# A change to a kernel

A Trainium2 kernel in raw Bass. Each change is traced through the code before it is run; then its result is given, and at the end why.

## The inputs

From the reference program:

~~~python
kernel_name = 'mk_adj_preln_d2_adj_64_4e852f'
_drawn_inputs = setup_inputs
def setup_inputs(seed: int = 0):
    np.random.seed(seed)
    _w = jnp.asarray
    def _rec_inputs():
        import jax
        import jax.numpy as jnp
        _gk = jax.random.key(seed)
        x = -0.000929 + 1 * jax.random.normal(jax.random.fold_in(_gk, 1), (8192, 64), jnp.float32)
        _a = jax.random.bernoulli(jax.random.fold_in(_gk, 2), 0.000488281, (8192, 8192))
        _a = jnp.logical_or(_a, jnp.swapaxes(_a, -1, -2))
        _a = jnp.logical_or(_a, jnp.eye(8192, dtype=bool))
        adj = _a.astype(jnp.int32)
        return x, adj
    x, adj = _rec_inputs()
    def _L0_gnn_setup():
        import jax, jax.numpy as jnp
        import numpy as np
        N = 16384
        D = 64
        key = jax.random.key(seed)
        kx, ka = jax.random.split(key)
        x = jax.random.normal(kx, (N, D), dtype=jnp.float32)
        adj = jax.random.randint(ka, (N, N), 0, 2, dtype=jnp.int32)
        return {'x': x, 'adj': adj}
    _L0_gnn_all = _L0_gnn_setup()
    _L0_gnn_in = {k: v for k, v in _L0_gnn_all.items() if k in ()}
    del _L0_gnn_all
    def _L1_gnn_setup():
        import jax, jax.numpy as jnp
        import numpy as np
        N = 12288
        IN_C = 64
        OUT_C = 64
        NEG_INF = -1000000000.0
        key = jax.random.key(seed)
        k1, k2, k3, k4 = jax.random.split(key, 4)
        x = jax.random.normal(k1, (N, IN_C), dtype=jnp.float32)
        edge_index = jax.random.randint(k2, (N, N), 0, 2, dtype=jnp.int32)
        weight_w = jax.random.normal(k3, (IN_C, OUT_C), dtype=jnp.float32) * (1.0 / np.sqrt(IN_C))
        weight_a = jax.random.normal(k4, (2 * OUT_C, 1), dtype=jnp.float32) * (1.0 / np.sqrt(OUT_C))
        bias = jnp.zeros((OUT_C,), dtype=jnp.float32)
        return {'x': x, 'edge_index': edge_index, 'weight_w': weight_w, 'weight_a': weight_a, 'bias': bias}
    _L1_gnn_all = _L1_gnn_setup()
    _L1_gnn_in = {k: v for k, v in _L1_gnn_all.items() if k in ('weight_w', 'weight_a', 'bias', )}
    del _L1_gnn_all
    return {
        "x": x,
        "adj": adj,
        "L1_gnn_weight_w": _L1_gnn_in["weight_w"],
        "L1_gnn_weight_a": _L1_gnn_in["weight_a"],
        "L1_gnn_bias": _L1_gnn_in["bias"],
    }
def setup_inputs(seed=0):
    import zlib
    import numpy as np
    out = dict(_drawn_inputs(seed))
    spreads = {'L1_gnn_bias': (0.0, 0.405)}
    factors = {'L1_gnn_weight_a': 2.908}
    for name, (base, spread) in spreads.items():
        noise = np.random.default_rng([zlib.crc32(name.encode()), seed]).standard_normal(out[name].shape)
        drawn = base * np.exp(spread * noise) if base else spread * noise
        out[name] = jnp.asarray(drawn.astype(out[name].dtype))
    for name, factor in factors.items():
        out[name] = (out[name] * factor).astype(out[name].dtype)
    return out
~~~

## The kernel

This version passes the check below. Parts that the changes do not touch are left out, as marked.

~~~python
import concourse.bass as bass
import concourse.mybir as mybir
from contextlib import ExitStack
F32 = mybir.dt.float32
BF16 = mybir.dt.bfloat16
FP8 = mybir.dt.float8e4
I32 = mybir.dt.int32
I8 = mybir.dt.int8
U8 = mybir.dt.uint8
U16 = mybir.dt.uint16
U32 = mybir.dt.uint32
ALU = mybir.AluOpType
ACT = mybir.ActivationFunctionType
AXX = mybir.AxisListType.X
RMAX = bass.bass_isa.ReduceOp.max
def gnn_two_layers(
    nc: bass.Bass,
    x: bass.AP,
    adj: bass.AP,
    weight_w: bass.AP,
    weight_a: bass.AP,
    bias: bass.AP,
    out: bass.AP,
):
    N, D = x.shape
    P = 128
    T = N // P
    HALF = T // 2
    SUP = 4
    NS = T // SUP
# ... lines 31 to 35 left out
    NCH = T // CT
# ... lines 37 to 41 left out
    KB = 1024
    HEAD = 4
    def done(k):
        return k + HEAD
    ctx = ExitStack()
    with ctx:
        def sb(name, shape, dt):
            return ctx.enter_context(nc.sbuf_tensor(name, shape, dt))
        def sem(name):
            return ctx.enter_context(nc.semaphore(name))
        words = sb("words", [P, NS, T, SUP, W1 // 2], U32)
        g_flat = sb("gparts", [P, T * 2 * 3 * DE], BF16)
        gparts = g_flat[:, :].rearrange("p (t g c d) -> p t g c d", t=T, g=2, c=3)
        arena = sb("arena", [P, 88 * KB], U8)
        ident = sb("ident", [P, P], F32)
        ones = sb("ones", [P, P], F32)
        pack4 = sb("pack4", [P, W4], BF16)
        s_col = sb("s_col", [P, T], F32)
        d_col = sb("d_col", [P, T], F32)
        w_cat = sb("w_cat", [D, D + 2], F32)
        wh_mean = sb("wh_mean", [P, D], F32)
        bias_b = sb("bias_b", [P, D], F32)
        flag = sb("flag", [P, 1], I32)
        d_abs = sb("d_abs", [P, 2], F32)
        psum = ctx.enter_context(nc.psum_tensor("psum", [P, 8, 512], F32))
# ... lines 67 to 72 stand in the diff
        def region(lo, size, dt):
            return arena[:, lo:lo + size].bitcast(dt)
        QUART = N // 4
        adj_in = region(0, 32 * KB, I32).rearrange("p (s n) -> p s n", s=4)
        clamped_adj = region(32 * KB, 8 * KB, FP8).rearrange("p (s t i) -> p s t i", s=2, t=HALF)
        words4 = region(40 * KB, 4 * KB, U16).rearrange("p (s t w) -> p s t w", s=4, t=HALF)
        mask0 = region(44 * KB, 8 * KB, U8).rearrange("p (s t i) -> p s t i", s=2, t=HALF)
        h_parts = region(52 * KB, 24 * KB, BF16).rearrange("p (t c d) -> p t c d", t=T, c=3)
        any4 = region(76 * KB, HALF * W4 * 2, U32).rearrange("p (t w) -> p t w", t=HALF)
        l0_sum = region(77 * KB, 6 * D * 4, F32).rearrange("p (s c d) -> p s c d", s=2, c=3)
# ... lines 83 to 89 stand in the diff
        wh_sum = super_rows(86 * KB + 64)
        small = region(87 * KB + 64, 8 * SUP * 4, F32).rearrange("p (k b) -> p k b", k=8)
        s_row = sb("s_row_sb", [1, SUPW], F32)
        g_full = sb("g_full", [P, 2, SUP, DE], F32)
        w_t = region(87 * KB + 256, D * 4, F32)[0:D]
        a_two = region(87 * KB + 512, 8, F32)[0:D]
        exps = region(87 * KB + 576, 2 * SUP * 4, F32).rearrange("p (g b) -> p g b", g=2)
        early = g_flat[:, :].bitcast(F32)
# ... lines 98 to 104 stand in the diff
        sign = region(32 * KB, 8 * KB, I8).rearrange("p (s t i) -> p s t i", s=2, t=CT // 2)
        sums = region(52 * KB, SUP * 2 * DE * 4, F32).rearrange("p (b g d) -> p b g d", b=SUP, g=2)
        s_rows = region(40 * KB, 4 * KB, F32).rearrange("p (s i) -> p s i", s=2)
        x1_back = region(59 * KB, 2 * KB, F32).rearrange("p (s b d) -> p s b d", s=2, b=SUP)
        factors = region(61 * KB, 2 * T * 4, F32).rearrange("p (t g) -> p t g", g=2)
        partial_back = region(54 * KB + 256, SUP * 2 * DE * 4 * 2, F32).rearrange("p (s n) -> p s n", s=2)
        assert T0 + NE <= NS - 3 and NE % 2 == 0
        def unfilled(sup):
            return words[:, sup, :, :, :].rearrange("p t b w -> p (t b w)").bitcast(U8).rearrange(
                "p (t i) -> p t i", t=CT)
        pair_edges, pair_low = unfilled(NS - 3), unfilled(NS - 2)
        tail = early[:, (NS - 4) * SUP * 3 * DE:]
        pair_s = tail[:, 0:2 * 2 * P].rearrange("p (n i) -> p n i", n=2)
        tail = tail[:, 2 * 2 * P:]
        pair_acc = tail[:, 0:12 * DE].rearrange("p (n c d) -> p n c d", n=4, c=3)
        pair_sums = tail[:, 12 * DE:16 * DE].rearrange("p (n d) -> p n d", n=4)
        pair_sign = [unfilled(NS - 1).bitcast(I8), tail[:, 16 * DE:16 * DE + CT * 2 * P // 4].bitcast(I8).rearrange(
            "p (t i) -> p t i", t=CT)]
        z_all = early[:, 0:T * P].rearrange("p (t i) -> p t i", t=T)
        edges1 = region(0, 8 * KB, U8).rearrange("p (t i) -> p t i", t=T)
        wh_all = region(8 * KB, T * DE * 4, F32).rearrange("p (t d) -> p t d", t=T)
        s_rows_all = region(50 * KB, 32 * KB, F32)
        row_max = region(26 * KB, P * 4, F32)
        m_diag = region(27 * KB, P * 4, F32)
        m_cols = region(28 * KB, 4 * 4, F32)
        out1 = region(29 * KB, DE * 4, F32)
        tmp = region(30 * KB, T * 4, F32)
        x1_all = region(32 * KB, 16 * KB, F32).rearrange("p (t d) -> p t d", t=T)
# ... lines 133 to 139 stand in the diff
        s_sups = s_dram.rearrange("a (s i) -> s a i", i=SUPW)
        def wait_apart(eng, s, value):
            eng.wait_ge(s, value)
            eng.sem_inc(waited[eng.engine], 1)
        class Chain:
            def __init__(self, eng, s, wait=None):
                self.eng, self.sem, self.n = eng, s, 0
                self.wait = wait or (lambda e, s, value: e.wait_ge(s, value))
            def link(self, ins):
                ins.then_inc(self.sem, 1)
                self.n = self.n + 1
                self.wait(self.eng, self.sem, self.n)
        def inverse_root(link, inv, var, t):
            link(nc.vector.reciprocal(inv, inv))
            link(nc.vector.tensor_tensor(t, inv, inv, ALU.mult))
            link(nc.vector.tensor_tensor(t, t, var, ALU.mult))
            link(nc.vector.tensor_scalar(t, t, -0.5, 1.5, ALU.mult, ALU.add))
            link(nc.vector.tensor_tensor(inv, inv, t, ALU.mult))
        x_in = [sem("x_in0"), sem("x_in1")]
        adj_landed = [sem(f"adj_landed{k}") for k in range(4)]
        clamped, packed, evacuated = sem("clamped"), sem("packed"), sem("evacuated")
        unpacked, multiplied = sem("unpacked"), sem("multiplied")
        sum_copied, sum_added = sem("sum_copied"), sem("sum_added")
        consts_ready, v_chain, p_chain = sem("consts_ready"), sem("v_chain"), sem("p_chain")
        ln_v, ln_a = [sem("ln_v0"), sem("ln_v1")], [sem("ln_a0"), sem("ln_a1")]
        ln_mean, rest_ready = sem("ln_mean"), sem("rest_ready")
        h_ready = [sem("h_ready0"), sem("h_ready1")]
        w_in, wt_ready, wt_copied = sem("w_in"), sem("wt_ready"), sem("wt_copied")
        wa_ready, w_cat_ready = sem("wa_ready"), sem("w_cat_ready")
# ... lines 169 to 175 stand in the diff
        NB = SUP
        TURNS = T // NB
        def turns(eng, body, between=None):
            body(0)
            with eng.Fori(1, T0) as turn:
                body(turn)
            with eng.Fori(T0, T0 + NE) as turn:
                body(turn, [(turn - T0, j) for j in range(2)])
            if between:
                between()
            with eng.Fori(T0 + NE, TURNS - 1) as turn:
                body(turn)
            body(TURNS - 1)
        SIGN_AT, SPREAD_AT, SPLIT_AT = ((0, 1), (2, 3)), (0, 4), (2, 5)
        MULTIPLY_AT, COPY_AT, STORE_AT, ADD_AT = ((3, 4), (6, 7)), (4, 7), (6, 8), (2, 3)
        def first(turn):
            return isinstance(turn, int) and turn == 0
        def last_turn(turn):
            return isinstance(turn, int) and turn == TURNS - 1
        signs_ready, low_ready, masks_ready = sem("signs_ready"), sem("low_ready"), sem("masks_ready")
        chunk_done, first_copied, sums_ready = sem("chunk_done"), sem("first_copied"), sem("sums_ready")
        rows_out, out_done, l1_v = sem("rows_out"), sem("out_done"), sem("l1_v")
        edges_ready, biased = sem("edges_ready"), sem("biased")
        gen_v, gen_turned, gen_mdiag, gen_m = sem("gen_v"), sem("gen_turned"), sem("gen_mdiag"), sem("gen_m")
        gen_max, gen_z, gen_exp, gen_e, gen_sum = (
            sem("gen_max"), sem("gen_z"), sem("gen_exp"), sem("gen_e"), sem("gen_sum"))
        gen_rows = sem("gen_rows")
        s_in, x1_in = [sem("s_in0"), sem("s_in1")], [sem("x1_in0"), sem("x1_in1")]
        gen_in, factors_in, factors_ready = sem("gen_in"), sem("factors_in"), sem("factors_ready")
        pair_s_in, pair_signs, pair_edges_ready, pair_low_ready, pair_masks = (
            sem("pair_s_in"), sem("pair_signs"), sem("pair_edges"), sem("pair_low"), sem("pair_masks"))
        pair_done, pair_copied, pair_chain, pair_added, pair_stored = (
            sem("pair_done"), sem("pair_copied"), sem("pair_chain"), sem("pair_added"), sem("pair_stored"))
        partial_in, mean_taken = [sem("partial_in0"), sem("partial_in1")], sem("mean_taken")
# ... lines 210 to 232 left out
        def edges_of(dve, s, par, c, lo):
            v, slot = order(s, par, c, lo)
            dve.wait_ge(chunk_done, done(v + 1 - 2))
            w16 = words[:, s, c * CT:(c + 1) * CT, :, :].rearrange("p t b w -> p (t b w)").bitcast(
# ... lines 237 to 256 left out
        def multiply1(pe, s, par, h, lo):
            v, slot = order(s, par, h // 2, lo)
            wait_apart(pe, masks_ready, done(v * 2 + h % 2 + 1))
            for k in range(HC):
                tt = h * HC + k
                for b in range(SUP):
                    for g, m in ((0, edges), (1, low)):
                        last = nc.tensor.matmul(
# ... lines 265 to 267 left out
                            start=(tt == lo * CT and g == 0), stop=(tt == T - 1), skip_group_check=True)
            if h % 2 == 1:
                last.then_inc(chunk_done, 1)
        with nc.Block() as block:
            @block.sync
            def _(sp):
                for k in range(2):
                    sp.dma_start(x_all[:, k], x_rows[:, k * HALF:(k + 1) * HALF, :]).then_inc(x_in[k], 16)
                def body(turn, pairs=()):
# ... lines 277 to 283 left out
                    for m in range(4 * NB):
                        sp.wait_ge(clamped, done(turn * (4 * NB) + m + 1 - 4))
                        sp.dma_start(adj_in[:, m % 4, :],
                                     adj_rows[turn * NB + m // 4, :, (m % 4) * QUART:(m % 4 + 1) * QUART]
                                     ).then_inc(adj_landed[m % 4], 16)
                turns(sp, body)
                for s in range(2):
                    sp.wait_ge(unpacked, done(2 * T - 2 + 2 * s))
                    load_s(sp, s, s)
                sp.wait_ge(x1_stored, 16 * NS)
                sp.wait_ge(wh_stored, 16 * NS + 16)
                sp.wait_ge(s_stored, 16 * NS + 16)
            @block.vector
            def _(dve):
                for s in (clamped, unpacked, centred, wh_copied, low_ready, masks_ready, pair_low_ready):
                    dve.sem_inc(s, HEAD)
                chain = Chain(dve, v_chain)
                link = chain.link
                def norm_early(stage, k):
                    dst, square_k = h_all[:, k], sq_all[k]
                    mean, inv, var, t = (st_all[:, k, n, :] for n in range(4))
                    parts = h_parts[:, k * HALF:(k + 1) * HALF]
                    def over_d(v):
                        return v.unsqueeze(2).broadcast_to([P, HALF, D])
                    if stage == 0:
                        dve.wait_ge(x_in[k], 16)
                        link(nc.vector.tensor_reduce(out=mean, in_=x_all[:, k], axis=AXX, op=ALU.add))
                        if k == 0:
                            link(nc.vector.tensor_scalar(mean, mean, 1.0 / D, None, ALU.mult))
                            nc.vector.tensor_tensor(dst, x_all[:, k], over_d(mean), ALU.subtract).then_inc(ln_v[k], 1)
                        else:
                            nc.vector.tensor_scalar(mean, mean, 1.0 / D, None, ALU.mult).then_inc(ln_mean, 1)
                    elif stage == 1:
                        dve.wait_ge(ln_a[k], 1)
                        link(nc.vector.tensor_reduce(out=var, in_=square_k, axis=AXX, op=ALU.add))
                        nc.vector.tensor_scalar(var, var, 1.0 / D, EPS, ALU.mult, ALU.add).then_inc(ln_v[k], 1)
# ... lines 320 to 327 left out
                    else:
                        dve.wait_ge(ln_a[k], 4)
                        nc.vector.tensor_tensor(parts[:, :, 2, :], square_k, parts[:, :, 1, :], ALU.subtract
                                                ).then_inc(h_ready[k], 1)
                def clamp(turn, r):
                    n = turn * (2 * NB) + r
                    wait_apart(dve, packed, done(n + 1 - 2))
                    for q in range(2):
                        wait_apart(dve, adj_landed[2 * (r % 2) + q], (turn * NB + (r // 2 + 1)) * 16)
                        nc.vector.tensor_scalar(
                            clamped_adj[:, r % 2, q * HALF // 2:(q + 1) * HALF // 2, :].rearrange("p t i -> p (t i)"),
                            adj_in[:, 2 * (r % 2) + q, :],
                            0.0, 2.0, ALU.max, ALU.min, saturate=False).then_inc(clamped, 1)
                def unpack(turn, r):
                    n = turn * (2 * NB) + r
# ... lines 343 to 346 left out
                    m16 = mask0[:, r % 2, :, :].rearrange("p t i -> p (t i)").bitcast(U16).rearrange(
                        "p (t k w) -> p t k w", t=HALF, k=4)
# ... lines 349 to 359 left out
                    hs = slice((r % 2) * HALF, (r % 2 + 1) * HALF)
                    nc.vector.scalar_tensor_tensor(
                        out=words[:, turn, hs, r // 2, :],
# ... lines 363 to 368 left out
                def centre(sup):
                    dve.wait_ge(sum_added, done(sup * SUP + SUP))
                    dve.wait_ge(turned, done(sup))
                    dve.wait_ge(v_chain, chain.n)
                    link(nc.vector.tensor_reduce(out=mean, in_=x1_sup, axis=AXX, op=ALU.add))
                    link(nc.vector.tensor_scalar(mean, mean, 1.0 / D, None, ALU.mult))
                    nc.vector.tensor_tensor(h1, x1_sup, over_d(mean), ALU.subtract).then_inc(centred, 1)
                    dve.wait_ge(centred, done(sup + 1))
                    link(nc.vector.tensor_tensor(square, h1, h1, ALU.mult))
                    link(nc.vector.tensor_reduce(out=var, in_=square, axis=AXX, op=ALU.add))
                    nc.vector.tensor_scalar(var, var, 1.0 / D, EPS, ALU.mult, ALU.add).then_inc(var_ready, 1)
# ... lines 380 to 385 left out
                def take_wh(sup):
# ... lines 387 to 391 left out
                    nc.vector.tensor_copy(s_col[:, bass.ds(sup * SUP, SUP)], got[:, :, D])
                    nc.vector.tensor_copy(d_col[:, bass.ds(sup * SUP, SUP)], got[:, :, D + 1])
# ... lines 394 to 402 left out
                LINKS = 3 * 2 * NB + 4 + 5
                count = [0]
                def body(turn, pairs=()):
                    if not isinstance(turn, int):
                        chain.n = turn * LINKS + (count[0] - LINKS)
                    elif turn:
                        chain.n = count[0] + (TURNS - 2) * LINKS
                    for r in range(2 * NB):
                        if r < 2 * NB - 1:
                            if not (first(turn) and r == 0):
                                clamp(turn, r + 1)
                        elif not last_turn(turn):
                            clamp(turn + 1, 0)
                        unpack(turn, r)
                        if first(turn):
# ... lines 418 to 434 left out
                    if first(turn):
# ... lines 436 to 438 left out
                def spread_pair(sup, j):
                    dve.wait_ge(pair_done, done(sup * 2 + j))
                    e_view = e16.rearrange("p (t b m w) -> p t b m w", b=2, m=8, w=W1)
                    w_pair = words[:, sup, 0:CT, 2 * j:2 * j + 2, :].bitcast(U16)
# ... lines 443 to 462 left out
                centre(NS - 1)
                split(dve, 0, 0, 3, 1)
                scale(NS - 1)
                edges_of(dve, 0, 0, 2, 1)
                split(dve, 0, 0, 4, 1)
                take_wh(NS - 1)
                dve.wait_ge(wh_copied, done(NS))
                link(nc.vector.tensor_reduce(out=d_abs[:, 0:1], in_=d_col[:, :], axis=AXX, op=ALU.max,
                                             apply_absolute_value=True))
                dve.sem_inc(d_abs_ready, 1)
# ... lines 473 to 475 left out
                dve.wait_ge(g_built, done(NS))
                link(nc.vector.tensor_reduce(out=square[:, 0, :], in_=wh_sum.rearrange("p b d -> p d b"),
                                             axis=AXX, op=ALU.add))
                dve.sem_inc(mean_sum_ready, 1)
# ... lines 480 to 489 left out
            def _(pe):
                pe.wait_ge(consts_ready, 1)
                for s in (packed, multiplied, turned, projected, chunk_done, pair_done):
                    pe.sem_inc(s, HEAD)
                def pack(turn, r):
                    n = turn * (2 * NB) + r
                    pe.wait_ge(clamped, done(n * 2 + 2))
                    wait_apart(pe, evacuated, done(n + 1 - 2))
                    for t in range(HALF):
# ... lines 499 to 501 left out
                def multiply(turn, r):
                    n = turn * (2 * NB) + r
                    bank = 4 + (r // 2) % 2
                    if r % 2 == 0:
                        pe.wait_ge(sum_copied, done(turn * NB + r // 2 + 1 - 2))
                    wait_apart(pe, unpacked, done(n + 1))
                    m8 = mask0[:, r % 2, :, :].bitcast(FP8)
                    for t in range(HALF):
                        tt = (r % 2) * HALF + t
                        last = nc.tensor.matmul(psum[:, bank, 0:3 * D], m8[:, t, :],
                                                h_parts[:, tt, :, :].rearrange("p c d -> p (c d)"),
                                                start=(tt == 0), stop=(tt == T - 1))
# ... lines 514 to 551 left out
                def body(turn, pairs=()):
                    for r in range(2 * NB):
                        pair_products(pairs, r)
                        if r < 2 * NB - 1:
                            pack(turn, r + 1)
                        elif not last_turn(turn):
                            pack(turn + 1, 0)
                        if first(turn) and r < 2:
                            pe.wait_ge(h_ready[r], 1)
                        multiply(turn, r)
                        if first(turn):
# ... lines 563 to 578 left out
                multiply1(pe, 0, 0, 2, 1)
                turn_h(NS - 1)
                multiply1(pe, 0, 0, 3, 1)
                project(NS - 1)
                for h in range(4, 7):
                    multiply1(pe, 0, 0, h, 1)
                pe.wait_ge(s_copied, done(NS))
                pe.wait_ge(mean_sum_ready, 1)
                nc.tensor.matmul(psum[:, 6, 0:D], ones[:, :], square[:, 0, :], start=True, stop=True
                                 ).then_inc(mean_ready, 1)
                multiply1(pe, 0, 0, 7, 1)
                pe.wait_ge(mean_taken, 1)
                for h in range(2, 4):
                    multiply1(pe, 1, 1, h, 1)
            @block.scalar
            def _(act):
                for s in (evacuated, sum_copied, dev_ready, h1_t_ready, s_copied, exp_ready, signs_ready, first_copied,
                          pair_signs, pair_copied):
                    act.sem_inc(s, HEAD)
                act.sem_inc(s_stored, 16)
                act.sem_inc(wh_stored, 16)
                act.sem_inc(pair_stored, 16)
                act.dma_start(w_cat[:, 0:D], weight_w).then_inc(w_in, 16)
# ... lines 602 to 608 stand in the diff
                        act.wait_ge(rest_ready, 1)
                    else:
                        act.wait_ge(ln_v[k], stage + 1)
                    if stage == 0:
                        nc.scalar.activation(sq_all[k], h_all[:, k], ACT.Square).then_inc(ln_a[k], 1)
                    elif stage == 1:
                        nc.scalar.activation(st_all[:, k, 1, :], st_all[:, k, 2, :], ACT.Sqrt).then_inc(ln_a[k], 1)
                    elif stage == 2:
                        nc.scalar.activation(parts[:, :, 0, :], h_all[:, k], ACT.Copy).then_inc(ln_a[k], 1)
                    else:
                        nc.scalar.activation(parts[:, :, 1, :], sq_all[k], ACT.Copy).then_inc(ln_a[k], 1)
                def evacuate(turn, r):
                    n = turn * (2 * NB) + r
                    act.wait_ge(packed, done(n + 1))
                    act.wait_ge(unpacked, done(n + 1 - 4))
                    nc.scalar.activation(words4[:, r % 4, :, :].rearrange("p t w -> p (t w)"),
                                         psum[:, r % 2, :], ACT.Copy).then_inc(evacuated, 1)
                def copy_sum(turn, r):
                    b = turn * NB + r // 2
                    act.wait_ge(multiplied, done(turn * (2 * NB) + r + 1))
                    act.wait_ge(sum_added, done(b + 1 - 2))
                    nc.scalar.activation(l0_sum[:, (r // 2) % 2, :, :].rearrange("p c d -> p (c d)"),
                                         psum[:, 4 + (r // 2) % 2, 0:3 * D], ACT.Copy, scale=0.5
                                         ).then_inc(sum_copied, 1)
                def store_x1(sup):
                    act.wait_ge(sum_added, done(sup * SUP + SUP))
                    act.dma_start(x1_sups[sup], x1_sup).then_inc(x1_stored, 16)
# ... lines 636 to 664 left out
                        last.then_inc(pair_signs, 1)
                def copy_pair(sup, j):
                    u = sup * 2 + j
                    wait_apart(act, pair_done, done(u + 1))
                    wait_apart(act, pair_added, done(u))
                    nc.scalar.activation(pair_acc.rearrange("p (b g) c d -> p b (g c d)", b=2),
                                         psum[:, 2:4, 0:6 * DE], ACT.Copy).then_inc(pair_copied, 1)
                def store_pair(sup, j):
                    act.wait_ge(pair_added, done(sup * 2 + j + 1))
                    act.dma_start(partial_dram[sup][:, j * 4 * DE:(j + 1) * 4 * DE],
                                  pair_sums.rearrange("p n d -> p (n d)")).then_inc(pair_stored, 16)
                def body(turn, pairs=()):
                    sup = turn - 1
                    for r in range(2 * NB):
                        if r < 2 * NB - 1:
                            evacuate(turn, r + 1)
                        elif not last_turn(turn):
                            evacuate(turn + 1, 0)
                        pair_copies(pairs, r)
                        if first(turn) and r == 0:
                            for stage, k in ((2, 1), (3, 1)):
                                norm_early(stage, k)
                        if last_turn(turn) and r == 6:
# ... lines 688 to 696 stand in the diff
                            store_x1(sup)
                        elif r == 1:
                            root(sup)
                        elif r == 3:
                            copy_turned(sup)
                        elif r == 4:
                            copy_s(sup)
                        elif r == 5:
                            take_exps(sup)
                        pair_steps(pairs, r)
                    pair_steps(pairs, 2 * NB)
                def pair_copies(pairs, r):
                    for n, (sup, j) in enumerate(pairs):
                        if r == COPY_AT[n]:
                            copy_pair(sup, j)
                def pair_steps(pairs, r):
                    for n, (sup, j) in enumerate(pairs):
                        for half in range(2):
                            if r == SIGN_AT[n][half]:
                                sign_pair(pairs, n, half)
                        if r == STORE_AT[n]:
                            store_pair(sup, j)
# ... lines 719 to 724 left out
                store_x1(NS - 1)
                signs(act, 0, 0, 3, 1)
                root(NS - 1)
                signs(act, 0, 0, 4, 1)
                copy_turned(NS - 1)
                signs(act, 0, 0, 5, 1)
                copy_s(NS - 1)
                take_exps(NS - 1)
# ... lines 733 to 737 left out
            def _(pool):
                chain = Chain(pool, p_chain, wait_apart)
                link = chain.link
                pool.sem_inc(sum_added, HEAD)
                pool.sem_inc(g_built, HEAD)
                pool.sem_inc(pair_added, HEAD)
                link(nc.gpsimd.memset(pack4[:, :], 0.0))
                for k in range(4):
                    for e in range(2):
                        link(nc.gpsimd.affine_select(
                            out=pack4[:, :], in_=pack4[:, :], compare_op=ALU.not_equal,
                            fill=float(4 ** (k + 4 * e)), base=-(32 * k + e), pattern=[[-2, W4]],
                            channel_multiplier=1))
                pool.sem_inc(consts_ready, 1)
                nc.gpsimd.memset(wh_sum, 0.0)
                nc.gpsimd.memset(ones[:, :], 1.0)
                link(nc.gpsimd.memset(ident[:, :], 0.0))
                link(nc.gpsimd.affine_select(out=ident[:, :], in_=ident[:, :], compare_op=ALU.not_equal,
                                             fill=1.0, base=0, pattern=[[-1, P]], channel_multiplier=1))
                pool.sem_inc(consts_ready, 1)
                pool.wait_ge(x_in[1], 16)
                pool.wait_ge(ln_mean, 1)
                nc.gpsimd.tensor_tensor(h_all[:, 1], x_all[:, 1], st_all[:, 1, 0, :].unsqueeze(2).broadcast_to(
                    [P, HALF, D]), ALU.subtract).then_inc(ln_v[1], 1)
                early_parts = h_parts[:, 0:HALF]
                pool.wait_ge(ln_a[0], 3)
                nc.gpsimd.tensor_tensor(sq_all[0], h_all[:, 0], early_parts[:, :, 0, :], ALU.subtract
                                        ).then_inc(rest_ready, 1)
# ... lines 766 to 790 stand in the diff
                        last = nc.gpsimd.tensor_tensor(g_full[:, g], wh, exps[:, g, :].unsqueeze(2).broadcast_to(
                            [P, SUP, DE]), ALU.mult)
                    link(last)
                    gp = gparts[:, bass.ds(sup * SUP, SUP), :, :, :].rearrange("p t g c d -> p g t c d")
                    for c in range(2):
                        for g in range(2):
                            last = nc.gpsimd.tensor_copy(gp[:, g, :, c, :], g_full[:, g])
                        link(last)
                        for g in range(2):
                            to = g_full[:, g] if c == 0 else gp[:, g, :, 2, :]
                            last = nc.gpsimd.tensor_tensor(to, g_full[:, g], gp[:, g, :, c, :], ALU.subtract)
                        link(last)
                    nc.gpsimd.tensor_tensor(wh_sum, wh_sum, wh[:, :, 0:D], ALU.add).then_inc(g_built, 1)
                def add_pair(sup, j):
                    u = sup * 2 + j
                    pool.wait_ge(pair_copied, done(u + 1))
                    nc.gpsimd.tensor_tensor(pair_acc[:, :, 1, :], pair_acc[:, :, 1, :], pair_acc[:, :, 2, :], ALU.add
                                            ).then_inc(pair_chain, 1)
                    wait_apart(pool, pair_chain, u + 1)
                    wait_apart(pool, pair_stored, u * 16 + 16)
                    nc.gpsimd.tensor_tensor(pair_sums, pair_acc[:, :, 0, :], pair_acc[:, :, 1, :], ALU.add
                                            ).then_inc(pair_added, 1)
                def add_pairs(pairs, r):
                    for n, (sup, j) in enumerate(pairs):
                        if r == ADD_AT[n]:
# ... lines 816 to 829 stand in the diff
                        if r == (3 if last_turn(turn) else 2) and not first(turn):
                            build(turn - 1)
                    if first(turn):
                        count[0] = chain.n
                turns(pool, body, between)
                build(NS - 1)
                pool.wait_ge(d_abs_ready, 1)
                nc.gpsimd.partition_all_reduce(d_abs[:, 1:2], d_abs[:, 0:1], P, RMAX).then_inc(d_all_ready, 1)
        fin = sb("fin", [P, SUP, 3], F32)
        PAIRS1, PAIRS0 = (NE - 2) // 2, (NE + 1) // 2
        def lo_of(s):
            return int(s < NE)
        def superblocks(eng, body):
            with eng.Fori(0, PAIRS1) as pair:
                for par in range(2):
                    body(pair * 2 + par, par, 1, 1, 1)
            for s in range(2 * PAIRS1, 2 * PAIRS0):
                body(s, s % 2, lo_of(s), lo_of(s + 1), lo_of(s + 2))
            with eng.Fori(PAIRS0, NS // 2 - 1) as pair:
                for par in range(2):
                    body(pair * 2 + par, par, 0, 0, 0)
            body(NS - 2, 0, 0, 0, None)
        with nc.Block() as block:
            @block.sync
            def _(sp):
                general = sp.value_load(flag[0:1, 0:1], min_val=0, max_val=1)
                with sp.If(general == 0):
# ... lines 857 to 880 left out
                    with sp.Fori(PAIRS0, NS // 2 - 1) as pair:
                        for par in range(2):
                            rows(pair * 2 + par, par, 0)
                    for par in range(2):
                        rows(NS - 2 + par, par, 0, more=False)
                with sp.Else():
                    sp.dma_start(s_rows_all, s_dram.broadcast_to([P, N])).then_inc(gen_in, 16)
                    for k in range(NS):
# ... lines 889 to 891 left out
                    with sp.Fori(0, NS) as s:
                        sp.wait_ge(gen_rows, done(s * SUP + SUP))
                        sp.dma_start(out_rows[s], x1_all[:, bass.ds(s * SUP, SUP), :]).then_inc(out_done, 16)
                sp.wait_ge(out_done, 16 * NS)
            @block.scalar
            def _(act):
                general = act.value_load(flag[0:1, 0:1], min_val=0, max_val=1)
                with act.If(general == 0):
# ... lines 900 to 917 left out
                    copy_first(NS - 1, 1, 0)
                with act.Else():
                    with act.Fori(0, T) as b:
# ... lines 921 to 923 left out
            def _(dve):
                general = dve.value_load(flag[0:1, 0:1], min_val=0, max_val=1)
                with dve.If(general == 0):
                    dve.sem_inc(rows_out, HEAD)
                    dve.sem_inc(sums_ready, HEAD)
# ... lines 929 to 932 left out
                    def finish(s, par, lo):
                        count = [0]
                        def link(ins):
                            count[0] += 1
                            ins.then_inc(l1_v, 1)
                            dve.wait_ge(l1_v, (s * (STEPS + 1) if lo else s * STEPS + NE) + count[0])
                        src = psum[:, 4 * par:4 * par + SUP, 0:6 * DE].rearrange("p b (g c d) -> p b g c d", g=2, c=3)
                        dve.wait_ge(first_copied, done(s + 1))
                        for c in (1, 2):
                            for g in range(2):
                                last = nc.vector.tensor_tensor(sums[:, :, g, :], sums[:, :, g, :], src[:, :, g, c, :],
                                                               ALU.add)
                            link(last)
                        dve.sem_inc(sums_ready, 1)
                        if lo:
                            dve.wait_ge(partial_in[par], (s - par) * 8 + 16)
                            link(nc.vector.tensor_tensor(
                                sums.rearrange("p b g d -> p (b g d)"), sums.rearrange("p b g d -> p (b g d)"),
                                partial_back[:, par], ALU.add))
                        dve.wait_ge(factors_ready, 1)
                        for g in range(2):
                            last = nc.vector.tensor_tensor(
                                sums[:, :, g, :], sums[:, :, g, :],
                                factors[:, bass.ds(s * SUP, SUP), g].unsqueeze(2).broadcast_to([P, SUP, DE]), ALU.mult)
                        link(last)
                        num = sums[:, :, 0, :]
                        link(nc.vector.tensor_tensor(num, num, sums[:, :, 1, :], ALU.add))
                        link(nc.vector.tensor_scalar(fin[:, :, 0], num[:, :, D], 0.0, None, ALU.is_equal))
                        link(nc.vector.tensor_tensor(fin[:, :, 1], num[:, :, D], fin[:, :, 0], ALU.add))
# ... lines 962 to 965 left out
                        link(nc.vector.tensor_tensor(num[:, :, 0:D], num[:, :, 0:D], sums[:, :, 1, 0:D], ALU.add))
                        link(nc.vector.tensor_tensor(num[:, :, 0:D], num[:, :, 0:D],
                                                     fin[:, :, 2].unsqueeze(2).broadcast_to([P, SUP, D]), ALU.mult))
                        xb = x1_back[:, par]
                        dve.wait_ge(biased, s + 1)
                        link(nc.vector.tensor_tensor(xb, xb, num[:, :, 0:D], ALU.add))
                        dve.sem_inc(rows_out, 1)
# ... lines 973 to 981 left out
                    finish(NS - 1, 1, 0)
                with dve.Else():
                    dve.sem_inc(gen_rows, HEAD)
                    STEPS = 19
                    w_view = words[:, :, :, :, :]
                    dve.wait_ge(gen_in, (NS + 2) * 16)
                    nc.vector.memset(wh_all[:, :, D:DE], 1.0)
                    nc.vector.tensor_tensor(x1_all, x1_all, bias_b[:, :].unsqueeze(1).broadcast_to([P, T, D]),
                                            ALU.add).then_inc(gen_v, 1)
                    dve.wait_ge(gen_v, 1)
                    with dve.Fori(0, NS) as s:
                        for k in range(SUP):
                            b = s * SUP + k
                            count = [0]
                            def link(ins):
                                count[0] += 1
                                ins.then_inc(gen_v, 1)
                                wait_apart(dve, gen_v, b * STEPS + count[0] + 1)
# ... lines 1000 to 1005 left out
                            link(nc.vector.tensor_scalar(tmp, d_col[:, :], d_abs[:, 1:2], None, ALU.add))
                            link(nc.vector.tensor_tensor(z_all, e8, tmp.unsqueeze(2).broadcast_to([P, T, P]), ALU.mult))
                            link(nc.vector.tensor_reduce(out=row_max, in_=z_all.rearrange("p t i -> p i t"),
                                                         axis=AXX, op=ALU.max))
                            dve.sem_inc(gen_max, 1)
# ... lines 1011 to 1014 left out
                            link(nc.vector.tensor_tensor(m_cols[:, 0:1], m_cols[:, 0:1], s_col[:, bass.ds(b, 1)], ALU.add))
# ... lines 1016 to 1018 left out
                            dve.sem_inc(gen_mdiag, 1)
                            link(nc.vector.tensor_tensor(
                                z_all, s_rows_all[:, bass.ds(b * P, P)].unsqueeze(1).broadcast_to([P, T, P]),
                                d_col[:, :].unsqueeze(2).broadcast_to([P, T, P]), ALU.add))
# ... lines 1023 to 1025 left out
                            link(nc.vector.tensor_tensor(
                                z_all, z_all, psum[:, 1, 0:P].unsqueeze(1).broadcast_to([P, T, P]), ALU.subtract))
                            link(nc.vector.tensor_scalar(z_all, z_all, 0.0, None, ALU.min))
                            dve.sem_inc(gen_z, 1)
                            wait_apart(dve, gen_exp, b + 1)
                            link(nc.vector.tensor_tensor(z_all, z_all, e8, ALU.mult))
                            dve.sem_inc(gen_e, 1)
# ... lines 1033 to 1035 left out
                            link(nc.vector.scalar_tensor_tensor(out=out1[:, 0:D], in0=wh_mean[:, :], scalar=m_cols[:, 2:3],
                                                                in1=out1[:, 0:D], op0=ALU.mult, op1=ALU.add))
                            link(nc.vector.tensor_tensor(out1[:, D:DE], out1[:, D:DE], m_cols[:, 2:3], ALU.add))
                            link(nc.vector.reciprocal(m_cols[:, 3:4], out1[:, D:DE]))
                            xb = x1_all[:, b, :]
                            nc.vector.scalar_tensor_tensor(out=xb, in0=out1[:, 0:D], scalar=m_cols[:, 3:4], in1=xb,
                                                           op0=ALU.mult, op1=ALU.add).then_inc(gen_rows, 1)
                            assert count[0] == STEPS
            @block.tensor
            def _(pe):
# ... lines 1046 to 1055 left out
                with pe.Else():
                    with pe.Fori(0, T) as b:
# ... lines 1058 to 1062 left out
                        for t in range(T):
                            last = nc.tensor.matmul(psum[:, 2, 0:DE], z_all[:, t, :], wh_all[:, t, :],
                                                    start=(t == 0), stop=(t == T - 1))
                        last.then_inc(gen_sum, 1)
            @block.gpsimd
            def _(pool):
                general = pool.value_load(flag[0:1, 0:1], min_val=0, max_val=1)
                with pool.If(general == 0):
                    with pool.Fori(0, NS // 2) as pair:
                        for par in range(2):
                            s = pair * 2 + par
                            wait_apart(pool, x1_in[par], pair * 16 + 16)
                            xb = x1_back[:, par]
                            nc.gpsimd.tensor_tensor(xb, xb, bias_b[:, :].unsqueeze(1).broadcast_to([P, SUP, D]),
                                                    ALU.add).then_inc(biased, 1)
def kernel(x, adj, L1_gnn_weight_w, L1_gnn_weight_a, L1_gnn_bias):
# ... lines 1079 to 1083 left out
    for name, a in (("x", x), ("adj", adj), ("weight_w", L1_gnn_weight_w),
# ... lines 1085 to 1087 left out
        args.append(nc.dram_tensor(name, a.shape, mybir.dt.from_np(a.dtype), kind="ExternalInput").ap())
    args.append(nc.dram_tensor("out", x.shape, mybir.dt.float32, kind="ExternalOutput").ap())
# ... lines 1090 to 1092 left out
~~~

## The check

Each version is built for the chip and then run in the instruction-level simulator with its race detector on. The run must end, and the outputs must be finite and agree with the reference within bounds. A version can fail by a data race, a semaphore race, a deadlock, NaN or inf, wrong values, a read of memory that it has not written, or a refusal by the build. The simulator fills memory that was never written with NaN and refuses most reads of bytes that still belong to an earlier tile. The race detector takes semaphore waits and drains, with what follows from them, as order. Queue order serves between TensorE's matmuls and transposes, except in the row-tile case below; on another engine it does not order a compute instruction's write after an earlier compute instruction's read, whatever the distance. It also counts as data races, when nothing orders them, two engines on one PSUM bank and 32-partition quadrant, reads included; two matmuls from different row tiles of one tiling mode into one bank and quadrant; and two Pool instructions in which different Q7 cores both read or both write the same 16 partitions, the cores being counted from each operand's start partition. A wait on an engine's compute instruction covers its earlier compute instructions. Most reads of SBUF or PSUM bytes last written under another tensor's name are refused, padding included.

## Change 1, to the kernel above

~~~diff
--- before.py
+++ after.py
@@ -67,6 +67,7 @@
         x1_dram = nc.dram_tensor("x1_rows", [NS, P, SUP * D], F32, kind="Internal").ap()
         wh_dram = nc.dram_tensor("wh_rows", [NS, P, SUP * D], F32, kind="Internal").ap()
         partial_dram = nc.dram_tensor("partial_sums", [NE, P, SUP * 2 * DE], F32, kind="Internal").ap()
+        base_dram = nc.dram_tensor("base_rows", [T, P, D], F32, kind="Internal").ap()
         s_dram = nc.dram_tensor("s_row", [1, N], F32, kind="Internal").ap()
         waited = {e.engine: sem(f"waited_{n}") for n, e in
                   (("act", nc.scalar), ("dve", nc.vector), ("pe", nc.tensor), ("pool", nc.gpsimd))}
@@ -83,7 +84,7 @@
         SD = SUP * D * 4
         def super_rows(lo):
             return region(lo, SD, F32).rearrange("p (b d) -> p b d", b=SUP)
-        x_sup, x1_sup = super_rows(79 * KB), super_rows(80 * KB)
+        base_sup, x1_sup = super_rows(79 * KB), super_rows(80 * KB)
         h1, square = super_rows(81 * KB), super_rows(82 * KB)
         h1_t = region(83 * KB, 2 * KB, F32)[0:D]
         wh = region(85 * KB, SUP * DE * 4, F32).rearrange("p (b d) -> p b d", b=SUP)
@@ -98,7 +99,9 @@
         HD = HALF * D
         x_all = early[:, 0:2 * HD].rearrange("p (k t d) -> p k t d", k=2, t=HALF)
         h_all = early[:, 2 * HD:4 * HD].rearrange("p (k t d) -> p k t d", k=2, t=HALF)
-        sq_all = [early[:, 4 * HD:5 * HD].rearrange("p (t d) -> p t d", t=HALF), x_all[:, 0]]
+        sq_all = [early[:, 4 * HD:5 * HD].rearrange("p (t d) -> p t d", t=HALF),
+                  words[:, NS - 2:NS, :, :, :].rearrange("p s t b w -> p (s t b w)").bitcast(F32).rearrange(
+                      "p (t d) -> p t d", t=HALF)]
         st_all = early[:, 5 * HD:5 * HD + 8 * HALF].rearrange("p (h k t) -> p h k t", h=2, k=4)
         edges = region(0, 16 * KB, U8).rearrange("p (s t i) -> p s t i", s=2, t=CT)
         low = region(16 * KB, 16 * KB, U8).rearrange("p (s t i) -> p s t i", s=2, t=CT)
@@ -133,7 +136,6 @@
         x_rows = x.rearrange("(t q) d -> q t d", q=P)
         out_rows = out.rearrange("(s b q) d -> s q b d", q=P, b=SUP)
         adj_rows = adj.rearrange("(b q) j -> b q j", q=P)
-        x_sups = x.rearrange("(s b q) d -> s q b d", q=P, b=SUP)
         x1_sups = x1_dram.rearrange("s q (b d) -> s q b d", b=SUP)
         wh_sups = wh_dram.rearrange("s q (b d) -> s q b d", b=SUP)
         s_pairs = s_dram.rearrange("a (s j i) -> s j a i", j=2, i=2 * P)
@@ -169,7 +171,8 @@
         centred, var_ready, dev_ready, h1_ready = sem("centred"), sem("var_ready"), sem("dev_ready"), sem("h1_ready")
         turned, h1_t_ready, projected = sem("turned"), sem("h1_t_ready"), sem("projected")
         s_copied, wh_copied, exp_ready, g_built = sem("s_copied"), sem("wh_copied"), sem("exp_ready"), sem("g_built")
-        x_landed, base_built = sem("x_landed"), sem("base_built")
+        base_ready, base_stored = [sem("base_ready0"), sem("base_ready1")], sem("base_stored")
+        base_in = [sem(f"base_in{b}") for b in range(SUP)]
         x1_stored, wh_stored, s_stored = sem("x1_stored"), sem("wh_stored"), sem("s_stored")
         d_abs_ready, d_all_ready, mean_sum_ready, mean_ready = (
             sem("d_abs_ready"), sem("d_all_ready"), sem("mean_sum_ready"), sem("mean_ready"))
@@ -602,7 +605,13 @@
                 with nc.allow_non_contiguous_dma(reason="128 numbers"):
                     act.dma_start(a_two, weight_a.rearrange("(k o) c -> o (k c)", k=2)).then_inc(w_in, 16)
                 act.dma_start(bias_b[:, :], bias.rearrange("(a d) -> a d", a=1).broadcast_to([P, D])).then_inc(w_in, 16)
-                act.dma_start(x_sup, x_sups[0]).then_inc(x_landed, 16)
+                def store_base():
+                    for k in range(2):
+                        act.wait_ge(base_ready[k], 1)
+                        act.dma_start(base_dram[k * HALF:(k + 1) * HALF].rearrange("t q d -> q t d"), x_all[:, k]
+                                      ).then_inc(base_stored, 16)
+                def load_base(turn, b):
+                    act.dma_start(base_sup[:, b, :], base_dram[turn * NB + b]).then_inc(base_in[b], 16)
                 def norm_early(stage, k):
                     parts = h_parts[:, k * HALF:(k + 1) * HALF]
                     if stage == 3 and k == 0:
@@ -688,9 +697,14 @@
                             signs(act, 0, 0, 2, 1)
                         if r % 2 == 1:
                             copy_sum(turn, r)
-                        if r == 6 and not last_turn(turn):
-                            act.wait_ge(base_built, turn + 1)
-                            act.dma_start(x_sup, x_sups[turn + 1]).then_inc(x_landed, 16)
+                        if first(turn) and r == 1:
+                            store_base()
+                        if first(turn) and r == 3:
+                            act.wait_ge(base_stored, 32)
+                        if r == 1 and not first(turn):
+                            load_base(turn, NB - 1)
+                        if r in (3, 5, 7) and not last_turn(turn):
+                            load_base(turn + 1, r // 2 - 1)
                         if first(turn):
                             continue
                         if r == 0:
@@ -766,25 +780,24 @@
                 pool.wait_ge(ln_a[0], 4)
                 nc.gpsimd.tensor_tensor(early_parts[:, :, 2, :], sq_all[0], early_parts[:, :, 1, :], ALU.subtract
                                         ).then_inc(h_ready[0], 1)
-                pool.wait_ge(h_ready[0], 1)
-                pool.wait_ge(h_ready[1], 1)
-                def base(turn):
-                    wait_apart(pool, x_landed, turn * 16 + 16)
-                    if not first(turn):
-                        pool.wait_ge(centred, done(turn))
-                        wait_apart(pool, x1_stored, turn * 16)
-                    hp = h_parts[:, bass.ds(turn * SUP, SUP), :, :]
-                    for c in range(3):
-                        ins = nc.gpsimd.tensor_tensor(x1_sup, x_sup if c == 0 else x1_sup, hp[:, :, c, :], ALU.add)
-                        link(ins)
-                    pool.sem_inc(base_built, 1)
+                for k in range(2):
+                    pool.wait_ge(h_ready[k], 1)
+                    nc.gpsimd.tensor_tensor(x_all[:, k], x_all[:, k], h_all[:, k], ALU.add).then_inc(base_ready[k], 1)
+                pool.wait_ge(base_ready[0], 1)
                 def add_sum(turn, r):
                     pool.wait_ge(sum_copied, done(turn * NB + r + 1))
                     a = l0_sum[:, r % 2, :, :]
                     link(nc.gpsimd.tensor_tensor(a[:, 1, :], a[:, 1, :], a[:, 2, :], ALU.add))
                     link(nc.gpsimd.tensor_tensor(a[:, 0, :], a[:, 0, :], a[:, 1, :], ALU.add))
-                    xb = x1_sup[:, r, :]
-                    nc.gpsimd.tensor_tensor(xb, xb, a[:, 0, :], ALU.add).then_inc(sum_added, 1)
+                    if first(turn):
+                        base = x_all[:, 0, r, :]
+                    else:
+                        if r == 0:
+                            pool.wait_ge(centred, done(turn))
+                            wait_apart(pool, x1_stored, turn * 16)
+                        wait_apart(pool, base_in[r], turn * 16)
+                        base = base_sup[:, r, :]
+                    nc.gpsimd.tensor_tensor(x1_sup[:, r, :], base, a[:, 0, :], ALU.add).then_inc(sum_added, 1)
                 def build(sup):
                     pool.wait_ge(exp_ready, done(sup + 1))
                     for g in range(2):
@@ -816,14 +829,13 @@
                             add_pair(sup, j)
                 def between():
                     pool.wait_ge(pair_stored, 2 * NE * 16 + 16)
-                LINKS = 3 + 2 * NB + 5
+                LINKS = 2 * NB + 5
                 count = [0]
                 def body(turn, pairs=()):
                     if not isinstance(turn, int):
                         chain.n = turn * LINKS + (count[0] - LINKS)
                     elif turn:
                         chain.n = count[0] + (TURNS - 2) * LINKS
-                    base(turn)
                     for r in range(NB):
                         add_sum(turn, r)
                         add_pairs(pairs, r)
~~~

### Trace

1. The diff, hunk by hunk.
- Hunk 1 adds DRAM tensor `base_dram` [T=64, P, D=64].
- Hunk 2 renames `x_sup` (arena 79 KB, 1 KB) to `base_sup`.
- Hunk 3 moves `sq_all[1]` from `x_all[:, 0]` to `words[:, NS-2:NS]`.
- Hunk 4 drops `x_sups`.
- Hunk 5 replaces `x_landed`, `base_built` by `base_ready[2]`, `base_stored`, `base_in[4]`.
- Hunk 6 adds `store_base` and `load_base` on ScalarE.
- Hunk 7 places them: store at turn 0 r=1, wait at r=3, loads at r=3,5,7 for turn+1 and at r=1 for b=3.
- Hunk 8 has Pool form x+h in place in `x_all`, and `add_sum` take its base from `x_all` (turn 0) or `base_sup`.
- Hunk 9 changes `LINKS` and drops `base(turn)`.

2. Does `sq_all[1]` fit? It needs 32*64*4 = 8192 bytes. With `pair_low` and `pair_sign[0]` each one superblock of `words`, and `edges` 16 KB for two chunks, a superblock is 4096 bytes, so two give 8192. ScalarE's `activation(sq_all[k], h_all[:, k], ACT.Square)` writes it before VectorE's reduce, which waits `ln_a[k], 1`. Superblocks 14 and 15 get other data only in pair turns and in turns 14 and 15, after `h_ready[1]` has gated `multiply`. This closes.

3. Is the in-place sum safe? Pool runs `x_all[:, k] += h_all[:, k]` after `h_ready[k]`. For k=0, `h_ready[0]` follows `ln_a[0] >= 4`, which follows `ln_v[0]`, VectorE's subtract that read `x_all[:, 0]`. For k=1 the old reader is Pool's own subtract; its completion gives `ln_v[1]`, ScalarE waits for that, VectorE waits `ln_a[1], 4`, and Pool waits `h_ready[1]`. `sq_all[1]` no longer lies over `x_all[:, 0]`, so x survives. The scaling of `h_all` is in lines left out, but the split `h_all - parts0` shows that it holds h. All operands are SBUF and start at partition 0, legal for Pool.

4. Can `gparts` destroy `x_all` too early? `build(0)` writes the first 3120 bytes of `g_flat` in turn 1. It waits `exp_ready, done(1)`, raised by ScalarE's `take_exps(0)` at turn 1 r=5, after ScalarE's `act.wait_ge(base_stored, 32)` at turn 0 r=3. Both stores have landed by then. Turn 0's Pool reads of `x_all[:, 0, r]` end in `sum_added`, which `centre(0)` needs ahead of the exps. This closes too.

5. Do the first trips stall? ScalarE at turn 0 r=1 runs `copy_sum(0, 1)`, then waits `base_ready[0]` and `[1]`. Pool needs only `h_ready` for these; `h_ready[1]` needs ScalarE's stages (2,1) and (3,1), issued at r=0. No cycle. Pool's own `wait_ge(base_ready[0], 1)` precedes turn 0's reads. DRAM rows are loaded only after `base_stored` reaches 32, the total of both stores.

6. Chain count: `add_sum` links 2 times, four times a turn = 8. `build` links 1 + 2*2 = 5. The new `LINKS = 2*NB + 5` = 13 agrees. Turn 0 has 8 links and sets `count[0]`, and turn t starts at `count[0] + (t-1)*13`.

7. Load counts. For b=0,1,2, turn t's load is issued in turn t-1 at r=3,5,7; `r // 2 - 1` gives 0,1,2. For b=3 it is issued in turn t at r=1. Each `base_in[b]` totals 16t, and Pool waits `base_in[r], turn * 16`. Turn 1: 16; turn 7: 112; turn 15: 240, with turn 15 issuing only b=3. The totals agree.

8. What keeps a load from overwriting a row Pool still reads? Start with b=3. At turn t r=0, `store_x1(t-1)` waits `sum_added, done(sup * SUP + SUP)` = done(4t), so block 4t-1, the last reader of `base_sup[:, 3]`, is finished. The load at r=1 is ordered.

9. Now b=0, turn 0 r=3: `load_base(1, 0)`. Turn 0 read `x_all`, so `base_sup` has no reader yet. Closed for that turn only.

10. Turn 1 r=3: `load_base(2, 0)` writes `base_sup[:, 0, :]`. Its previous reader is Pool's `add_sum(1, 0)`, block 4, whose completion brings `sum_added` to done(5). Just before, ScalarE ran `copy_sum(1, 3)`: b = 4 + 1 = 5, with `act.wait_ge(sum_added, done(b + 1 - 2))` = done(4). That covers blocks 0 to 3, not block 4. `store_x1(0)` at r=0 is also done(4). The copy wait protects `l0_sum`, which has two slots, so it lags two blocks; the load needs a lag of one.

11. Is block 4's add reached another way? `copy_sum(1, 3)` waits `multiplied, done(12)`. TensorE `multiply(1, 2)` waits `sum_copied, done(4)`, a ScalarE signal, plus `unpacked`. VectorE's `centre(0)` waits `sum_added, done(4)`. `evacuate(1, 4)` waits `packed` and `unpacked`. Pool's later signal in turn 1 is `g_built` from `build(0)`, behind `exp_ready`, which ScalarE raises only at r=5; so it cannot have been awaited at r=3. `waited[pool]` has no visible waiter. Parts of `root` and of VectorE's body are left out; no printed line carries done(5) to ScalarE before r=3.

12. Middle trip, turn 7: r=3 needs done(29) and has done(28). r=5 writes row 1 and needs done(30), while `copy_sum` gives done(29). r=7 writes row 2 and needs done(31), while `copy_sum` gives done(30). In a pair turn, `store_pair` at r=6 waits for an add Pool issued after row 2's sum, so r=7 may be covered there; r=3 is not, since `copy_pair` first waits at r=4 and for the previous turn's pair. Turn 15 loads no row 0.

13. The same gap touches `base_in[0]`: Pool's wait for 16 in turn 1 has no order before the second load's increments. The Trainium skill on DMA warns that two DMAs sharing one semaphore can satisfy a wait early (why a DMA increments its semaphore by 16). That is a semaphore race by the same missing edge. The DMA's data write into `base_sup` precedes its increments, so the overlap on data is met first. With real timing Pool's small add likely finishes long before r=3, so values would probably be right; the race detector asks for order, not elapsed time.

14. Weighing. The early sum, the aliasing, the chain count and the DRAM round trip all close. The write-after-read on `base_sup[:, 0, :]` between ScalarE's DMA at turn 1 r=3 and Pool's `add_sum(1, 0)` has no visible edge on any schedule. The semaphore race on `base_in[0]` ranks second. The forecast is a data race; the remaining doubt is an ordering in the lines left out.

Verdict before the run: it fails with a data race (chance of passing: 10 in 100).

### Result

The version failed with a data race.

~~~text
RaceCondition: Single-core race (core 0)
WRITE(arena) without proper synchronization with prior op READ(arena) which is Pool instruction #38, but this WRITE is only synchronized with Pool instructions through #35. The current op is SDMA packets on HWDGE queue of Activation (qActDynamicHW) engines 0,1,2,3,4,5,6,7,8,9,10,11,12,13,14,15 (#10 on engine 0).
Prior Instruction I-7087 :  PL TensorTensor out=[dt.float32@arena_set+20480:[[22528, 128], [1, 64]]] in=[dt.float32@arena_set+20224:[[22528, 128], [1, 64]], dt.float32@arena_set+19712:[[22528, 128], [1, 64]]] op=AluOpType.add  update:S[sum_added]++1
Current Instruction I-6328 : ACT DMACopy out=[dt.float32@arena_set+20224:[[22528, 128], [1, 64]], R64[Activation_bcreg0_lo:Activation_bcreg0_hi]] in=[dt.float32@base_rows_set:R[Activation_tmp_6326][[64, 128], [1, 64]], R64[Activation_bcreg0_lo:Activation_bcreg0_hi]] queue=qActDynamicHW mode=Copy oob_is_err=True cce_op=AluOpType.bypass single_packet=False ant_dge_precooked=True  update:S[base_in0]+=16
~~~

## Trying a fix

Step 10 found this. The READ at `arena` +20224 (79 KB, `base_sup` row 0) is Pool #38, the `sum_added` add; `base_in0` names `load_base(..., 0)`. Coverage through #35 stops before that block's two links and add. `load_base` must itself wait for its row's last reader.

~~~diff
--- before.py
+++ after.py
@@ -612,4 +612,5 @@
                                       ).then_inc(base_stored, 16)
                 def load_base(turn, b):
+                    act.wait_ge(sum_added, done(turn * NB + b + 1 - NB))
                     act.dma_start(base_sup[:, b, :], base_dram[turn * NB + b]).then_inc(base_in[b], 16)
                 def norm_early(stage, k):
~~~

Loading row b for turn t now waits for block 4(t-1)+b, covering all four rows and ordering each `base_in` increment after Pool's previous wait. Each awaited add needs a `copy_sum` already issued two steps earlier and precedes `build`'s wait for `exp_ready`, so no cycle appears. Row 3's wait repeats `store_x1`'s. The main risk is another fault hidden so far, perhaps around the moved `sq_all[1]` in omitted lines. Chance of passing: 85 in 100.

The patched version passed the check.

The run confirms that the waits in `load_base` remove the reported race without a deadlock; the patched version was not run on a chip. The patch cures the fault. Turn 0's three waits order more than needed, since `base_sup` has no reader yet, and row 3's wait adds no order to that of `store_x1`. The forecast's "precedes `build`'s wait" is false for row 3: that add follows `build(turn - 1)`, whose `exp_ready` ScalarE raised before the load.

## Why change 1 failed

The rule is the check's: a semaphore wait or a drain, with what follows from them, must order a DMA's write after a compute instruction's read. The Trainium skill's architecture overview also calls unsynchronised access to the same memory a real hazard. Before the change, ScalarE waited `base_built, turn + 1` before it reloaded `x_sup`. Whether a chip would overwrite the row in time is unclear (not run): Pool's row 0 add also waits for `centred`, whose place in VectorE's turn is left out.

The trace in hindsight. The forecast was right, and step 10 decided it. Step 3 is incomplete: "the old reader is Pool's own subtract" omits VectorE's `tensor_reduce` over `x_all[:, 1]`, which Pool's `ln_mean` wait orders. Step 13's "Pool's small add likely finishes long before r=3" is a guess that leaves out the `centred` wait. Its second fault, the semaphore race on `base_in[0]`, was not reported. The patched version lacks it, because the next row 0 load waits for the add that follows Pool's `base_in` wait. Step 11's doubt about left-out ScalarE and VectorE lines is settled: no edge reached the load. Step 2 rests on a superblock size whose `W1` is not printed.

To carry over. When a DMA prefetch into a single-slot row is placed beside an existing wait, compute that wait's value for the row's last reader. Here the wait at hand was written for the two slots of `l0_sum`, and it stopped one block short of the row's last reader.
